# A change to a kernel

A Trainium2 kernel in raw Bass. Each change is traced through the code before it is run; then its result is given, and at the end why.

## The inputs

The reference program's inputs, by name, type and shape:

~~~text
x: float32 [1250, 512]
src: int32 [20000]
dst: int32 [20000]
edge_weight: float32 [20000]
L0_gnn_W1: float32 [512, 512]
L0_gnn_b1: float32 [512]
L0_gnn_W2: float32 [512, 512]
L0_gnn_b2: float32 [512]
L0_gnn_W_ih: float32 [1536, 512]
L0_gnn_W_hh: float32 [1536, 512]
L0_gnn_b_ih: float32 [1536]
L0_gnn_b_hh: float32 [1536]
L0_gnn_W_fc: float32 [512, 512]
L0_gnn_b_fc: float32 [512]
L1_gnn_W1: float32 [512, 512]
L1_gnn_b1: float32 [512]
L1_gnn_gamma: float32 [512]
L1_gnn_beta: float32 [512]
L1_gnn_W2: float32 [512, 512]
L1_gnn_b2: float32 [512]
L2_gnn_gate_W: float32 [512, 4]
L2_gnn_gate_b: float32 [4]
L2_gnn_Wl: float32 [4, 2, 512, 512]
L2_gnn_bl: float32 [4, 2, 512]
L2_gnn_Wr: float32 [4, 2, 512, 512]
L3_gnn_W: float32 [512, 512]
~~~

## The kernel

This version passes the check below. Parts that the changes do not touch are left out, as marked.

~~~python
from contextlib import ExitStack
import concourse.bass as bass
from concourse import mybir
ACT = mybir.ActivationFunctionType
ALU = mybir.AluOpType
AX = mybir.AxisListType
F32 = mybir.dt.float32
F16 = mybir.dt.float16
BF16 = mybir.dt.bfloat16
I32 = mybir.dt.int32
N, D, E = 1250, 512, 20000
P = 128
NP, NT = 125, 10
KT = D // P
EP, ET = 125, 160
EH = ET // 2
WD = 25
NW = N // WD
NCH = [(0, 417), (417, 834), (834, 1250)]
NE = 4
LN_EPS = 1e-5
HS = 4096.0
ROUND = 1.5 * 2.0 ** 24
XS, MS = 2.0 ** 10, 2.0 ** 15
L2_STEPS = 24
WSLOT = KT * D
def layout(nc, io):
    ctx = ExitStack()
    with ctx:
        def sb(name, shape, dt=F32):
            return ctx.enter_context(nc.sbuf_tensor(name, shape, dt))
        def sem(name):
            return ctx.enter_context(nc.semaphore(name))
        adj = sb("adj", [P, NT * N])
        big = sb("big", [P, (N + 1) * 12])
# ... lines 36 to 39 left out
        ws = sb("ws", [P, 2 * WSLOT])
        psum = ctx.enter_context(nc.psum_tensor("psum", [P, 8, 512], F32))
        adj_v = adj[:].rearrange("p (t n) -> p t n", n=N)
        wt_v = big[:, 0:NT * N].rearrange("p (t n) -> p t n", n=N)
# ... lines 44 to 46 left out
        invdeg_row = big[:, tail + N:tail + 2 * N]
# ... lines 48 to 50 left out
        fc_bias = r2_f[:, 4400:4400 + D]
        def weight(ap):
            return ap.rearrange("p (k n) -> p k n", k=KT)
        def wslot(i):
            return weight(ws[:, i * WSLOT:(i + 1) * WSLOT])
# ... lines 56 to 59 left out
        agg_x = [a.bitcast(F16).rearrange("p (a n) -> p a n", a=2) for a in
                 (big[:, tail:tail + N], big[:, tail + N:tail + 2 * N], adj[:, at:at + N], adj[:, at + N:at + 2 * N])]
        l2_bias = adj[:, at + 2 * N:at + 2 * N + D]
        at += 2 * N + D
        l2_tmp = [adj[0:NP, at + i * D:at + (i + 1) * D] for i in range(2)]
        layer1_f32 = [adj[:, at + i * D:at + (i + 1) * D] for i in range(2)]
        l2w16 = [adj[:, i * WSLOT:(i + 1) * WSLOT].bitcast(F16).rearrange("p (a k n) -> p a k n", a=2, k=KT) for i in range(4)]
        mean16 = big[:, 0:NT * N].bitcast(F16).rearrange("p (t a n) -> p t a n", t=NT, a=2)
        rows16 = hn_f.bitcast(F16).rearrange("p (t a n) -> p t a n", t=NT, a=2)
        r1_16 = r1[:].rearrange("p k n -> p (k n)").bitcast(F16).rearrange("p (a k n) -> p a k n", a=2, k=KT)
        r2_16 = r2_f.bitcast(F16).rearrange("p (a k n) -> p a k n", a=2, k=KT)
        mean_f32 = ws[0:NP, 0:N]
        iota16 = r2_f[:, 0:625].bitcast(F16)
        src_hot = r2_f[:, 625:625 * 3].bitcast(BF16).rearrange("p (h n) -> p h n", h=2)
        dst_hot = r2_f[:, 3125:3225].bitcast(BF16).rearrange("p (h n) -> p h n", h=2)
# ... lines 75 to 91 left out
        ones = sb("ones", [P, P])
        bounds = sb("bounds", [1, 4, NW], I32)
        inv_col = sb("inv_col", [P, NT])
        bcol = sb("bcol_sb", [P, 56])
        b1c, b2c, bihc, bhhc = bcol[:, 0:4], bcol[:, 4:8], bcol[:, 8:20], bcol[:, 20:32]
        gamc, betc, blc = bcol[:, 32:36], bcol[:, 36:40], bcol[:, 40:56]
        gate_w = sb("gate_w", [P, KT, NE])
# ... lines 99 to 118 left out
        minus_half = sb("minus_half", [P, 1])
        ebias = sb("ebias", [P, KT])
        warm = sb("warm", [P, 1])
        top = sb("top", [P, 6])
        esc = sb("esc", [P, 8])
        d_cnt = nc.dram_tensor("edge_counts", [NT, NP, N], F32, kind="Internal").ap()
        d_wt = nc.dram_tensor("edge_weights", [NT, NP, N], F32, kind="Internal").ap()
        d_adj = nc.dram_tensor("adj_rows", [NT, NP, N], F32, kind="Internal").ap()
        d_invdeg = nc.dram_tensor("invdeg", [NP, N], F32, kind="Internal").ap()
        sems = {}
        def s(name):
            if name not in sems:
                sems[name] = sem(name)
            return sems[name]
        block = ctx.enter_context(nc.Block())
        def w_rows(dst_ap, src):
            return dst_ap, src.rearrange("(k p) n -> p k n", p=P)
        def tiles(ap):
            return ap.rearrange("t p n -> p t n")
        @block.sync
        def _(sp):
# ... lines 140 to 154 left out
            sp.wait_ge(s("win_weights"), NW + 2)
            sp.dma_start(tiles(d_wt), wt_v[0:NP]).then_inc(s("wt_out"), 16)
            sp.wait_ge(s("invdeg_ready"), 1)
            sp.dma_start(d_invdeg, invdeg_row[0:NP]).then_inc(s("invdeg_out"), 16)
            sp.wait_ge(s("tr_stored"), 3 * NT)
            sp.dma_start(tiles(d_adj), wt_v[0:NP]).then_inc(s("adj_out"), 16)
            sp.wait_ge(s("h2_done"), NT)
            for g, place in enumerate((weight(whh[0]), weight(whh[1]), wslot(1))):
# ... lines 163 to 176 left out
            for c in range(2):
                sp.wait_ge(s(f"gru_put{c}"), N + 1)
            sp.dma_start(l1_bias, io["l1_b1"].partition_broadcast(P)).then_inc(s("l1b1_in"), 16)
            sp.dma_start(invdeg_row[0:NP], d_invdeg).then_inc(s("invdeg_in"), 16)
            sp.wait_ge(s("cnt_out0"), 16)
            sp.wait_ge(s("cnt_out1"), 16)
            sp.dma_start(wt_v[0:NP], tiles(d_cnt)).then_inc(s("cnt_in"), 16)
            sp.wait_ge(s("l1h1_stored"), NT)
            sp.dma_start(l1_bias, io["l1_b2"].partition_broadcast(P)).then_inc(s("l1b2_in"), 16)
            def l2_weights(e, layer):
                for m, name in enumerate((f"Wl{layer}", f"Wr{layer}")):
                    sp.dma_start(wslot(m), io[name][bass.ds(e, 1)].rearrange("e (k p) n -> p (e k) n", p=P)).then_inc(s(f"ew{layer}_in"), 16)
            sp.wait_ge(s("l1h2_done"), NT)
            sp.wait_ge(s("mean_ready"), NT)
            l2_weights(0, 0)
            with sp.Fori(0, NE) as e:
                sp.wait_ge(s("ew0_split"), e + 1)
                l2_weights(e, 1)
                sp.wait_ge(s("eout_stored"), e * NT)
                sp.dma_start(l2_bias, io["bl1"][bass.ds(e, 1)].rearrange("e d -> (e d)").partition_broadcast(P)).then_inc(s("eb_in"), 16)
                sp.wait_ge(s("ew1_split"), e + 1)
                l2_weights(sp.snap((e + 1) % NE), 0)
            sp.wait_ge(s("ew0_split"), NE + 1)
            sp.dma_start(*w_rows(wslot(0), io["l3_W"])).then_inc(s("l3w_in"), 16)
            sp.wait_ge(s("eadd"), NE * NT)
            sp.wait_ge(s("wt_out"), 16)
            sp.dma_start(adj_v[0:NP], tiles(d_wt)).then_inc(s("wt_in"), 16)
# ... lines 204 to 208 left out
        def _(pool):
# ... lines 210 to 212 left out
            pool.memset(minus_half[:], -0.5).then_inc(s("const"), 1)
            pool.memset(big[:, N * 12:], 0.0).then_inc(s("const"), 1)
            pool.wait_ge(s("ident0"), 1)
            pool.affine_select(out=ident[:], in_=ident[:], compare_op=ALU.not_equal, fill=1.0, base=0,
# ... lines 217 to 223 left out
            with pool.Fori(0, NW // 2) as i:
                for u in range(2):
# ... lines 226 to 231 left out
                    pool.wait_ge(s("parts_sum"), w + 1)
                    pool.tensor_copy(wt_v[0:NP, :, bass.ds(w * WD, WD)], c[:, :, 0:WD]).then_inc(s("win_weights"), 1)
            pool.wait_ge(s("deg1_col"), 1)
            pool.tensor_tensor(inv_col[0:NP], inv_col[0:NP], minus_half[0:NP, 0:1].to_broadcast([NP, NT]), ALU.pow).then_inc(s("inv_col_ready"), 1)
            pool.wait_ge(s("top_part"), 1)
            pool.partition_all_reduce(wmax[:, 7:8], wmax[:, 6:7], P, bass.bass_isa.ReduceOp.max).then_inc(s("top_all"), 1)
            for c in range(2):
                pool.sem_inc(s(f"gru_kept{c}"), 2)
            with pool.Fori(0, N // 2) as i:
                for u in range(2):
                    t = 2 * i + u
                    for c in range(2):
                        pool.wait_ge(s(f"gru_upd{c}"), t + 1)
                        pool.tensor_copy(r1[:, 2 * c:2 * c + 2, bass.ds(t, 1)], upd[:, 1 - u, c, 2:14:7]).then_inc(s(f"gru_kept{c}"), 1)
            def roots(n0, n1):
                for n in range(n0, n1):
                    p = slice(0, P) if NT <= n < NT + KT else slice(0, NP)
                    pool.wait_ge(s("var"), n + 1)
                    pool.tensor_tensor(mv[p, 2:3], mv[p, 2:3], minus_half[p, 0:1], ALU.pow).then_inc(s("root"), 1)
            roots(0, 2 * NT + KT)
            pool.wait_ge(s("top_part"), 2)
            pool.partition_all_reduce(top[:, 4:5], top[:, 5:6], P, bass.bass_isa.ReduceOp.max).then_inc(s("top_all"), 1)
            for n in range(2 * NE + 1):
                pool.wait_ge(s("top_part"), n + 3)
                pool.partition_all_reduce(top[:, 3:4], top[:, 2:3], P, bass.bass_isa.ReduceOp.max).then_inc(s("top_all"), 1)
            roots(2 * NT + KT, 4 * NT + KT)
        @block.tensor
        def _(pe):
            mm = nc.tensor.matmul
            def out_rows(i, bank0, done, stored, base=0):
                if i >= 4:
                    pe.wait_ge(s(stored), base + i - 3)
                return psum[:, bank0 + i % 4]
            def rows_product(name, bank0, cols, w, base=0, before=None):
                for t in range(NT):
                    if before:
                        before(t)
                    o = out_rows(t, bank0, None, f"{name}_stored", base)
                    for k in range(KT):
                        m = mm(o[0:NP], cols[:, k, t * NP:(t + 1) * NP], w[:, k], start=(k == 0), stop=(k == KT - 1))
                    m.then_inc(s(f"{name}_done"), 1)
            def agg_cols(name, bank0, rows, mat):
                i = 0
                for f in range(KT):
                    for n0, n1 in NCH:
                        o = out_rows(i, bank0, None, f"{name}_stored")
                        for t in range(NT):
                            m = mm(o[:, 0:n1 - n0], rows[0:NP, t, f * P:(f + 1) * P], mat[0:NP, t, n0:n1],
                                   start=(t == 0), stop=(t == NT - 1))
                        m.then_inc(s(f"{name}_done"), 1)
                        i += 1
            def turn(name, t, bank0):
                pe.wait_ge(s(f"{name}_ln"), t + 1)
                if t >= 4:
                    pe.wait_ge(s(f"{name}_turned"), t - 3)
                for k in range(KT):
                    m = nc.tensor.transpose(psum[:, bank0 + t % 4, k * NP:(k + 1) * NP], xr[0:NP, t, k * P:(k + 1) * P], ident[0:NP, 0:NP])
                m.then_inc(s(f"{name}_turn"), 1)
# ... lines 290 to 336 left out
            def inv_everywhere(h1_tile):
                if h1_tile == 2:
                    pe.wait_ge(s("inv_col_ready"), 1)
                    for t in range(NT):
                        m = mm(psum[:, 4 + t // 4, (t % 4) * NP:(t % 4 + 1) * NP], inv_col[0:NP, t:t + 1].to_broadcast([NP, P]), ident[0:NP, 0:NP],
                               start=True, stop=True, skip_group_check=True)
                    m.then_inc(s("inv_rows"), 1)
# ... lines 344 to 375 left out
            def gru_gate(u, c, kc, g, pieces=every):
                for j, k in pieces:
                    at = (4 if g == 2 else 3) * j
                    for part in range(2):
                        m = mm(psum[:, 4 * c + g, at:at + 2], whh16[g][:, part, 2 * kc + k, (2 * c + j) * P:(2 * c + j + 1) * P],
                               h16[:, u, kc, k], start=(kc == 0 and j == 0 and k == 0 and part == 0),
                               stop=(kc == 1 and k == 1 and part == 1), skip_group_check=True)
                return m
# ... lines 384 to 432 left out
            m.then_inc(s("logits"), 1)
            def mm_parts(o, a, b, start, stop):
                for i, (pa, pb) in enumerate(((0, 0), (0, 1), (1, 0))):
                    m = mm(o, a(pa), b(pb), start=start and i == 0, stop=stop and i == 2)
                return m
            pe.wait_ge(s("mean_ready"), NT)
            pe.wait_ge(s("x_split"), NT)
            i = 0
            for f in range(KT):
                for n0, n1 in NCH:
                    o = out_rows(i, 4, None, "aggx_stored")
                    for t in range(NT):
                        m = mm_parts(o[:, 0:n1 - n0], lambda a: rows16[0:NP, t, a, f * P:(f + 1) * P], lambda a: mean16[0:NP, t, a, n0:n1],
                                     t == 0, t == NT - 1)
                    m.then_inc(s("aggx_done"), 1)
                    i += 1
            pe.wait_ge(s("aggx_stored"), 12)
            pe.wait_ge(s("x_split"), NT + KT)
            pe.wait_ge(s("gates_read"), 1)
            with pe.Fori(0, NE // 2) as ei:
                for u in range(2):
                    e = 2 * ei + u
                    b0, b1 = (0, 4) if u == 0 else (4, 0)
                    pe.wait_ge(s("ew0_split"), e + 1)
                    i = 0
# ... lines 458 to 466 left out
                    pe.wait_ge(s("ew1_split"), e + 1)
                    pe.wait_ge(s("eout_stored"), e * NT)
                    for t in range(NT):
                        o = out_rows(t, b1, None, "u_stored", e * NT)
                        for k in range(KT):
                            m = mm_parts(o[0:NP], lambda a: r1_16[:, a, k, t * NP:(t + 1) * NP], lambda a: l2w16[2][:, a, k], k == 0, k == KT - 1)
                        m.then_inc(s("u_done"), 1)
                    for d in range(NT):
                        o = out_rows(d, b0, None, "eout_stored", e * NT)
                        for k in range(KT):
                            mm_parts(o[0:NP], lambda a: r1_16[:, a, k, d * NP:(d + 1) * NP], lambda a: l2w16[3][:, a, k], k == 0, False)
                        if d == 0:
                            pe.wait_ge(s("u_stored"), e * NT + NT)
                        for t in range(NT):
                            m = mm_parts(o[0:NP], lambda a: mean16[0:NP, t, a, d * NP:(d + 1) * NP], lambda a: rows16[0:NP, t, a], False, t == NT - 1)
                        m.then_inc(s("eout_done"), 1)
            for t in range(NT):
                turn("l2", t, 0)
# ... lines 485 to 495 left out
        def _(act):
# ... lines 497 to 509 left out
            def take_rows(name, bank0, base=0):
                for t in range(NT):
                    act.wait_ge(s(f"{name}_done"), base + t + 1)
                    nc.scalar.copy(hn[0:NP, t], psum[0:NP, bank0 + t % 4]).then_inc(s(f"{name}_stored"), 1)
            def take_turned(name, bank0, to=r2):
                for t in range(NT):
                    act.wait_ge(s(f"{name}_turn"), t + 1)
                    nc.scalar.copy(to[:, :, t * NP:(t + 1) * NP], psum[:, bank0 + t % 4, 0:4 * NP].rearrange("p (k n) -> p k n", k=KT)).then_inc(s(f"{name}_turned"), 1)
            act.wait_ge(s("const"), 9)
            nc.scalar.copy(warm[:], ident[:, 0:1]).then_inc(s("warm"), 1)
            act.sem_inc(s("win_read"), 2)
            with act.Fori(0, NW // 2) as i:
                for u in range(2):
                    w = 2 * i + u
                    acc = psum[0:NP, 2 * u:2 * u + 2, 0:500].rearrange("p b (t c) -> p b t c", c=100)
                    act.wait_ge(s("win_done"), w + 1)
                    nc.scalar.copy(adj_v[0:NP, :, bass.ds(w * WD, WD)].rearrange("p (b t) c -> p b t c", b=2), acc[:, :, :, 0:WD]).then_inc(s("win_counts"), 1)
                    act.wait_ge(s("win_weights"), w + 1)
                    nc.scalar.copy(cparts[u][0:NP].rearrange("p (b t) c -> p b t c", b=2), acc[:, :, :, WD:4 * WD]).then_inc(s("parts_ready"), 1)
                    act.wait_ge(s("parts_ready"), w + 1)
                    act.sem_inc(s("win_read"), 1)
# ... lines 531 to 539 left out
            def put(t, c, g):
                columns = psum[:, 4 * c + 2, 3:8:4] if g == 2 else psum[:, 4 * c + g, 2:6:3]
                return nc.scalar.copy(columns, big[:, bass.ds(t * 12 + c * 6 + 2 * g, 2)])
# ... lines 543 to 549 left out
                    def gate_r(c):
                        act.wait_ge(s(f"gru_r_sum{c}"), t + 1)
                        nc.scalar.activation(mul_n[:, c, 3:8:4], sum_rz[:, c, 0, 2:6:3], ACT.Sigmoid).then_inc(s(f"gru_r{c}"), 1)
                    def gate_z(c):
                        act.wait_ge(s(f"gru_z_sum{c}"), t + 1)
                        nc.scalar.activation(upd_mul[:, c, 2:14:7], sum_rz[:, c, 1, 2:6:3], ACT.Sigmoid).then_inc(s(f"gru_z{c}"), 1)
                    def gate_n(c):
                        act.wait_ge(s(f"gru_n_sum{c}"), t + 1)
                        nc.scalar.activation(upd_add[:, c, 0:14:7], sum_n[:, c, 3:8:4], ACT.Tanh).then_inc(s(f"gru_n{c}"), 1)
# ... lines 559 to 572 left out
            for f in range(KT):
                act.wait_ge(s("bn_ready"), f + 1)
                nc.scalar.activation(r1[:, f], r1[:, f], ACT.Relu, scale=bnc[:, 0, f:f + 1], bias=bnc[:, 1, f:f + 1]).then_inc(s("l1norm"), 1)
            take_turned("l1out", 4, r1)
            act.wait_ge(s("l1out_done"), NT)
            for t in range(NT):
                act.wait_ge(s("l1out_ln"), t + 1)
                nc.scalar.activation(rows16[0:NP, t, 0], xr[0:NP, t], ACT.Copy, scale=XS).then_inc(s("x_hi"), 1)
            act.wait_ge(s("l1out_turned"), NT)
            for k in range(KT):
                nc.scalar.activation(r2_16[:, 0, k], r1[:, k], ACT.Copy, scale=XS).then_inc(s("x_hi"), 1)
            act.wait_ge(s("gate_in"), 1)
            nc.scalar.activation(gates[0:NP], gates[0:NP], ACT.Exp).then_inc(s("gate_exp"), 1)
            act.wait_ge(s("mean_ready"), NT)
            i = 0
            for f in range(KT):
                for n0, n1 in NCH:
                    act.wait_ge(s("aggx_done"), i + 1)
                    nc.scalar.activation(agg_x[f][:, 0, n0:n1], psum[:, 4 + i % 4, 0:n1 - n0], ACT.Copy, scale=1.0 / MS).then_inc(s("part_hi"), 1)
                    i += 1
            act.wait_ge(s("x_split"), NT + KT)
            with act.Fori(0, NE // 2) as ei:
                for u in range(2):
                    e = 2 * ei + u
                    b0, b1 = (0, 4) if u == 0 else (4, 0)
                    act.wait_ge(s("ew0_split"), e + 1)
                    nc.scalar.copy(ebias[:], blc[:, bass.ds(e * KT, KT)]).then_inc(s("ebias"), 1)
                    act.wait_ge(s("ebias"), 2 * e + 1)
                    nc.scalar.activation(ebias[:], ebias[:], ACT.Copy, scale=esc[:, 1:2]).then_inc(s("ebias"), 1)
                    act.wait_ge(s("ebias"), 2 * e + 2)
                    act.wait_ge(s("eadd"), e * NT)
                    i = 0
                    for f in range(KT):
                        for n0, n1 in NCH:
# ... lines 607 to 609 left out
                            for to in (layer1_f32[i % 2][:, 0:n1 - n0], r1_16[:, 0, f, n0:n1]):
                                m = nc.scalar.activation(to, psum[:, b0 + i % 4, 0:n1 - n0], ACT.Relu, scale=esc[:, 3:4], bias=ebias[:, f:f + 1])
                            m.then_inc(s("layer1_stored"), 1)
                            i += 1
                    for t in range(NT):
                        act.wait_ge(s("u_done"), e * NT + t + 1)
                        nc.scalar.activation(rows16[0:NP, t, 0], psum[0:NP, b1 + t % 4], ACT.Copy, scale=1.0 / MS).then_inc(s("part_hi"), 1)
            take_turned("l2", 0)
            take_rows("z", 4)
        @block.vector
        def _(dve):
            v = nc.vector
            linked, roots = [0], [0]
            def link(ins):
                linked[0] += 1
                ins.then_inc(s("dve_link"), 1)
                dve.wait_ge(s("dve_link"), linked[0])
            def ln_rows(t, name):
                x = xr[0:NP, t]
                link(v.bn_stats(stat[0:NP, 0], x))
                link(v.bn_aggr(mv[0:NP, 0:2], stat[0:NP, 0]))
                roots[0] += 1
                v.tensor_scalar(mv[0:NP, 2:3], mv[0:NP, 1:2], LN_EPS, None, ALU.add).then_inc(s("var"), 1)
                dve.wait_ge(s("root"), roots[0])
                v.tensor_scalar(x, x, mv[0:NP, 0:1], mv[0:NP, 2:3], ALU.subtract, ALU.mult).then_inc(s(name), 1)
            dve.wait_ge(s("edges_in"), 48)
            link(v.tensor_copy(e_stage[0:EH, 0:2], e_int[0:EH]))
# ... lines 637 to 697 left out
            for c, (n0, n1) in enumerate(NCH):
                dve.wait_ge(s("deg"), c + 1)
                v.tensor_scalar(inv_row[:, n0:n1], psum[:, 4 + c, 0:n1 - n0], 1.0, None, ALU.add).then_inc(s("deg1"), 1)
                link(v.tensor_scalar(invdeg_row[:, n0:n1], psum[:, 4 + c, 0:n1 - n0], 1.0, None, ALU.max))
            dve.wait_ge(s("deg1_turn"), 1)
            v.tensor_copy(inv_col[0:NP], psum[0:NP, 7, 0:NT]).then_inc(s("deg1_col"), 1)
            link(v.reciprocal(invdeg_row, invdeg_row))
            dve.sem_inc(s("invdeg_ready"), 1)
            dve.wait_ge(s("inv_rows"), 1)
            for b in range(3):
                n0, n1 = 4 * NP * b, min(4 * NP * (b + 1), N)
# ... lines 709 to 716 left out
            for d in range(NT):
                for q in range(3):
                    n = 3 * d + q
                    dve.wait_ge(s("tr_done"), n + 1)
                    width = min(4, NT - 4 * q) * NP
                    v.tensor_copy(wt_v[0:NP, d, 4 * q * NP:4 * q * NP + width], psum[0:NP, n % 4, 0:width]).then_inc(s("tr_stored"), 1)
            dve.wait_ge(s("whh_in"), 48)
            for g, place in enumerate((whh[0], whh[1], ws[:, WSLOT:2 * WSLOT])):
# ... lines 725 to 729 left out
            dve.sem_inc(s("top_part"), 1)
            dve.wait_ge(s("top_all"), 1)
            link(v.tensor_scalar(wmax[:, 7:8], wmax[:, 7:8], 2.0 ** -60, None, ALU.max))
            bits = wmax[:, 7:8].bitcast(I32)
# ... lines 734 to 740 left out
            def split(g, source):
                flat = whh[g].bitcast(F16)
                hi, lo = flat[:, 0:WSLOT], flat[:, WSLOT:2 * WSLOT]
                sc = scw[:, 1:2] if g == 1 else scw[:, 0:1]
                link(v.tensor_scalar(hi, source, sc, None, ALU.mult))
                link(v.scalar_tensor_tensor(out=lo, in0=source, scalar=sc, in1=hi, op0=ALU.mult, op1=ALU.subtract))
                dve.sem_inc(s("whh_split"), 1)
# ... lines 748 to 756 left out
            dve.wait_ge(s("adj_out"), 16)
            dve.wait_ge(s("invdeg_out"), 16)
            i = 0
            for g in range(3):
# ... lines 761 to 792 left out
            signs_v = signs[:].rearrange("p (j a) -> p j a", a=2)
            def sevens(ap):
                return ap.rearrange("p (j a) -> p j a", a=7)
            def scan_rz(t, c, g):
                dve.wait_ge(s(f"gru_{'rz'[g]}_mm{c}"), t + 1)
                v.tensor_tensor_scan(sum_rz[:, c, g], mul_rz[:], psum[:, 4 * c + g, 0:6], 0.0, ALU.mult, ALU.add).then_inc(s(f"gru_{'rz'[g]}_sum{c}"), 1)
            def scan_n(t, c):
                dve.wait_ge(s(f"gru_n_mm{c}"), t + 1)
                dve.wait_ge(s(f"gru_r{c}"), t + 1)
                v.tensor_tensor_scan(sum_n[:, c], mul_n[:, c], psum[:, 4 * c + 2, 0:8], 0.0, ALU.mult, ALU.add).then_inc(s(f"gru_n_sum{c}"), 1)
            def update(t, u, c):
                dve.wait_ge(s(f"gru_kept{c}"), t + 1)
                dve.wait_ge(s(f"gru_fresh{c}"), t + 1)
                for gate in "zn" if c == 0 else "nz":
                    dve.wait_ge(s(f"gru_{gate}{c}"), t + 1)
                v.tensor_tensor_scan(upd[:, 1 - u, c], upd_mul[:, c], upd_add[:, c], 0.0, ALU.mult, ALU.add).then_inc(s(f"gru_upd{c}"), 1)
            def parts(t, u, c):
                dve.wait_ge(s(f"gru_upd{c}"), t + 1)
                new = sevens(upd[:, 1 - u, c])
                v.tensor_tensor(h16[:, 1 - u, c], new[:, :, 3:6:2], new[:, :, 5:7], ALU.subtract).then_inc(s(f"gru_state{c}"), 1)
                v.tensor_tensor(sevens(upd_add[:, c])[:, :, 1:3], new[:, :, 2:3].broadcast_to([P, 2, 2]), signs_v, ALU.mult).then_inc(s(f"gru_fresh{c}"), 1)
            with dve.Fori(0, N // 2) as i:
# ... lines 815 to 835 left out
            dve.wait_ge(s("cnt_in"), 16)
            dve.wait_ge(s("invdeg_in"), 16)
            for t in range(NT):
                link(v.scalar_tensor_tensor(out=mean_f32, in0=wt_v[0:NP, t], scalar=MS, in1=invdeg_row[0:NP], op0=ALU.mult, op1=ALU.mult))
                link(v.tensor_copy(mean16[0:NP, t, 0], mean_f32))
                v.tensor_tensor(mean16[0:NP, t, 1], mean_f32, mean16[0:NP, t, 0], ALU.subtract).then_inc(s("mean_ready"), 1)
                dve.wait_ge(s("mean_ready"), t + 1)
            for f in range(KT):
                for c, (n0, n1) in enumerate(NCH):
                    dve.wait_ge(s("l1agg_stored"), 3 * f + c + 1)
                    link(v.bn_stats(stat[:, c], r1[:, f, n0:n1]))
# ... lines 847 to 860 left out
                v.tensor_tensor(xr[0:NP, t], psum[0:NP, t % 4], xr[0:NP, t], ALU.add).then_inc(s("l1out_stored"), 1)
                dve.wait_ge(s("l1out_stored"), t + 1)
                ln_rows(t, "l1out_ln")
            for t in range(NT):
                dve.wait_ge(s("x_hi"), t + 1)
                v.scalar_tensor_tensor(out=rows16[0:NP, t, 1], in0=xr[0:NP, t], scalar=XS, in1=rows16[0:NP, t, 0], op0=ALU.mult, op1=ALU.subtract).then_inc(s("x_split"), 1)
            expert, steps = [None], [0]
            def step(ins):
                if expert[0] is None:
                    link(ins)
                else:
                    steps[0] += 1
                    ins.then_inc(s("l2_link"), 1)
                    dve.wait_ge(s("l2_link"), expert[0] * L2_STEPS + steps[0])
            def power(to, of, shift):
                step(v.tensor_scalar(to.bitcast(I32), of.bitcast(I32), 0x7F800000, None, ALU.bitwise_and))
                step(v.tensor_scalar(to.bitcast(I32), to.bitcast(I32), -1.0, (shift + 2 * 127) * one, ALU.mult, ALU.add))
            def largest(layer, n_in, part):
                if part == 0:
                    dve.wait_ge(s(f"ew{layer}_in"), n_in)
                    step(v.tensor_reduce(top[:, 0:1], ws[:], AX.X, ALU.max))
                else:
                    step(v.tensor_reduce(top[:, 1:2], ws[:], AX.X, ALU.min))
                    step(v.tensor_scalar(top[:, 1:2], top[:, 1:2], -1.0, None, ALU.mult))
                    v.tensor_tensor(top[:, 2:3], top[:, 0:1], top[:, 1:2], ALU.max).then_inc(s("top_part"), 1)
            def scales(layer, n_all):
                dve.wait_ge(s("top_all"), n_all)
                step(v.tensor_scalar(top[:, 3:4], top[:, 3:4], 2.0 ** -60, None, ALU.max))
                if layer == 0:
                    step(v.tensor_scalar(top[:, 5:6], top[:, 3:4], 2.0 * D, top[:, 4:5], ALU.mult, ALU.add))
                    power(esc[:, 0:1], top[:, 3:4], 13)
                    power(esc[:, 1:2], top[:, 5:6], 10)
                    step(v.tensor_scalar(esc[:, 5:6].bitcast(I32), esc[:, 0:1].bitcast(I32), -1.0, 2 * 127 * one, ALU.mult, ALU.add))
                    step(v.scalar_tensor_tensor(out=esc[:, 3:4], in0=esc[:, 5:6], scalar=1.0 / XS, in1=esc[:, 1:2], op0=ALU.mult, op1=ALU.mult))
                else:
                    power(esc[:, 2:3], top[:, 3:4], 9)
                    for a, b in ((5, 1), (6, 2)):
                        step(v.tensor_scalar(esc[:, a:a + 1].bitcast(I32), esc[:, b:b + 1].bitcast(I32), -1.0, 2 * 127 * one, ALU.mult, ALU.add))
                    step(v.tensor_tensor(esc[:, 4:5], esc[:, 5:6], esc[:, 6:7], ALU.mult))
            def split_weight(layer, m):
                to = l2w16[2 * layer + m]
                scale = esc[:, 2 * layer:2 * layer + 1]
                step(v.tensor_scalar(to[:, 0], wslot(m), scale, None, ALU.mult))
                last = v.scalar_tensor_tensor(out=to[:, 1], in0=wslot(m), scalar=scale, in1=to[:, 0], op0=ALU.mult, op1=ALU.subtract)
                if m == 1:
                    last.then_inc(s(f"ew{layer}_split"), 1)
            link(v.tensor_reduce(top[:, 0:1], blc, AX.X, ALU.max))
            link(v.tensor_reduce(top[:, 1:2], blc, AX.X, ALU.min))
            link(v.tensor_scalar(top[:, 1:2], top[:, 1:2], -1.0, None, ALU.mult))
            v.tensor_tensor(top[:, 5:6], top[:, 0:1], top[:, 1:2], ALU.max).then_inc(s("top_part"), 1)
            dve.wait_ge(s("top_all"), 2)
            for part in range(2):
                largest(0, 32, part)
            dve.wait_ge(s("logits"), 1)
# ... lines 915 to 931 left out
            for k in range(KT):
                dve.wait_ge(s("x_hi"), NT + k + 1)
                v.scalar_tensor_tensor(out=r2_16[:, 1, k], in0=r1[:, k], scalar=XS, in1=r2_16[:, 0, k], op0=ALU.mult, op1=ALU.subtract).then_inc(s("x_split"), 1)
            scales(0, 3)
            i = 0
            for f in range(KT):
                for n0, n1 in NCH:
                    dve.wait_ge(s("part_hi"), i + 1)
                    v.scalar_tensor_tensor(out=agg_x[f][:, 1, n0:n1], in0=psum[:, 4 + i % 4, 0:n1 - n0], scalar=1.0 / MS,
                                           in1=agg_x[f][:, 0, n0:n1], op0=ALU.mult, op1=ALU.subtract).then_inc(s("aggx_stored"), 1)
                    if i in (2, 5):
                        split_weight(0, i // 3)
                    i += 1
            with dve.Fori(0, NE // 2) as ei:
                for u in range(2):
                    e = 2 * ei + u
# ... lines 948 to 950 left out
                    for f in range(KT):
                        for n0, n1 in NCH:
                            dve.wait_ge(s("layer1_stored"), e * 12 + i + 1)
                            v.tensor_tensor(r1_16[:, 1, f, n0:n1], layer1_f32[i % 2][:, 0:n1 - n0], r1_16[:, 0, f, n0:n1], ALU.subtract).then_inc(s("layer1_split"), 1)
                            if i in (4, 5):
                                largest(1, e * 32 + 32, i - 4)
                            if i == 7:
                                scales(1, 2 * e + 4)
                            if i in (8, 10):
                                split_weight(1, i // 2 - 4)
                            i += 1
                    for t in range(NT):
                        dve.wait_ge(s("part_hi"), 12 + e * NT + t + 1)
                        v.scalar_tensor_tensor(out=rows16[0:NP, t, 1], in0=psum[0:NP, b1 + t % 4], scalar=1.0 / MS, in1=rows16[0:NP, t, 0],
                                               op0=ALU.mult, op1=ALU.subtract).then_inc(s("u_stored"), 1)
                    dve.wait_ge(s("eb_in"), e * 16 + 16)
                    for t in range(NT):
                        tmp = l2_tmp[t % 2]
                        dve.wait_ge(s("eout_done"), e * NT + t + 1)
                        v.scalar_tensor_tensor(out=tmp, in0=psum[0:NP, b0 + t % 4], scalar=esc[0:NP, 4:5], in1=l2_bias[0:NP], op0=ALU.mult, op1=ALU.add).then_inc(s("eout_stored"), 1)
                        dve.wait_ge(s("eout_stored"), e * NT + t + 1)
                        v.tensor_scalar(tmp, tmp, 0.0, gsel[0:NP, bass.ds(e, 1), t:t + 1].rearrange("p a t -> p (a t)"), ALU.max, ALU.mult).then_inc(s("eweighted"), 1)
                        dve.wait_ge(s("eweighted"), e * NT + t + 1)
                        v.tensor_tensor(xr[0:NP, t], xr[0:NP, t], tmp, ALU.add).then_inc(s("eadd"), 1)
                        if t in (2, 3):
                            largest(0, e * 32 + 64, t - 2)
                        if t == 5:
                            scales(0, 2 * e + 5)
                        if t in (6, 7):
                            split_weight(0, t - 6)
                    assert steps[0] == L2_STEPS
            dve.wait_ge(s("eadd"), NE * NT)
            for t in range(NT):
                ln_rows(t, "l2_ln")
            dve.wait_ge(s("l2_ln"), NT)
            for t in range(NT):
                dve.wait_ge(s("l3_done"), t + 1)
                v.scalar_tensor_tensor(out=xr[0:NP, t], in0=psum[0:NP, t % 4], scalar=0.0, in1=xr[0:NP, t], op0=ALU.max, op1=ALU.add).then_inc(s("l3_stored"), 1)
                dve.wait_ge(s("l3_stored"), t + 1)
                ln_rows(t, "final_ln")
def kernel(**inputs):
# ... lines 992 to 995 left out
    def cols(x):
        return x.reshape(-1, P).T
# ... lines 998 to 1010 left out
    io = {k[3:]: nc.dram_tensor(k, x.shape, mybir.dt.from_np(x.dtype), kind="ExternalInput").ap() for k, x in arrays.items()}
    io["out"] = nc.dram_tensor("out", (N, D), F32, kind="ExternalOutput").ap()
# ... lines 1013 to 1016 left out
~~~

## The check

Each version is built for the chip and then run in the instruction-level simulator with its race detector on. The run must end, and the outputs must be finite and agree with the reference within bounds. A version can fail by a data race, a semaphore race, a deadlock, NaN or inf, wrong values, a read of memory that it has not written, or a refusal by the build. The simulator fills memory that was never written with NaN and refuses most reads of bytes that still belong to an earlier tile.

## Change 1, to the kernel above

~~~diff
--- before.py
+++ after.py
@@ -21,8 +21,10 @@
 LN_EPS = 1e-5
 HS = 4096.0
 ROUND = 1.5 * 2.0 ** 24
-XS, MS = 2.0 ** 10, 2.0 ** 15
-L2_STEPS = 24
+XS = 2.0 ** 10
+US = 2.0 ** -15
+EXACT = 2048.0
+L2_STEPS = 35
 WSLOT = KT * D
 def layout(nc, io):
     ctx = ExitStack()
@@ -64,11 +66,12 @@
         l2_tmp = [adj[0:NP, at + i * D:at + (i + 1) * D] for i in range(2)]
         layer1_f32 = [adj[:, at + i * D:at + (i + 1) * D] for i in range(2)]
         l2w16 = [adj[:, i * WSLOT:(i + 1) * WSLOT].bitcast(F16).rearrange("p (a k n) -> p a k n", a=2, k=KT) for i in range(4)]
-        mean16 = big[:, 0:NT * N].bitcast(F16).rearrange("p (t a n) -> p t a n", t=NT, a=2)
+        cnt16 = big[:, 0:NT * N].bitcast(F16).rearrange("p (t a n) -> p t a n", t=NT, a=2)
         rows16 = hn_f.bitcast(F16).rearrange("p (t a n) -> p t a n", t=NT, a=2)
         r1_16 = r1[:].rearrange("p k n -> p (k n)").bitcast(F16).rearrange("p (a k n) -> p a k n", a=2, k=KT)
         r2_16 = r2_f.bitcast(F16).rearrange("p (a k n) -> p a k n", a=2, k=KT)
-        mean_f32 = ws[0:NP, 0:N]
+        cnt_f32 = ws[0:NP, 0:N]
+        invdeg_l2 = adj[:, 2 * WSLOT:2 * WSLOT + N]
         iota16 = r2_f[:, 0:625].bitcast(F16)
         src_hot = r2_f[:, 625:625 * 3].bitcast(BF16).rearrange("p (h n) -> p h n", h=2)
         dst_hot = r2_f[:, 3125:3225].bitcast(BF16).rearrange("p (h n) -> p h n", h=2)
@@ -92,6 +95,7 @@
         ones = sb("ones", [P, P])
         bounds = sb("bounds", [1, 4, NW], I32)
         inv_col = sb("inv_col", [P, NT])
+        invdeg_col = sb("invdeg_col", [P, NT])
         bcol = sb("bcol_sb", [P, 56])
         b1c, b2c, bihc, bhhc = bcol[:, 0:4], bcol[:, 4:8], bcol[:, 8:20], bcol[:, 20:32]
         gamc, betc, blc = bcol[:, 32:36], bcol[:, 36:40], bcol[:, 40:56]
@@ -119,12 +123,16 @@
         minus_half = sb("minus_half", [P, 1])
         ebias = sb("ebias", [P, KT])
         warm = sb("warm", [P, 1])
+        agg_scale = sb("agg_scale", [P, NT])
+        cnt_max = sb("cnt_max", [P, NT])
+        cnt_top = sb("cnt_top", [P, 2])
+        has_lo = sb("has_lo", [1, 1], I32)
         top = sb("top", [P, 6])
         esc = sb("esc", [P, 8])
         d_cnt = nc.dram_tensor("edge_counts", [NT, NP, N], F32, kind="Internal").ap()
         d_wt = nc.dram_tensor("edge_weights", [NT, NP, N], F32, kind="Internal").ap()
         d_adj = nc.dram_tensor("adj_rows", [NT, NP, N], F32, kind="Internal").ap()
-        d_invdeg = nc.dram_tensor("invdeg", [NP, N], F32, kind="Internal").ap()
+        d_invdeg = nc.dram_tensor("invdeg", [P, N], F32, kind="Internal").ap()
         sems = {}
         def s(name):
             if name not in sems:
@@ -155,7 +163,7 @@
             sp.wait_ge(s("win_weights"), NW + 2)
             sp.dma_start(tiles(d_wt), wt_v[0:NP]).then_inc(s("wt_out"), 16)
             sp.wait_ge(s("invdeg_ready"), 1)
-            sp.dma_start(d_invdeg, invdeg_row[0:NP]).then_inc(s("invdeg_out"), 16)
+            sp.dma_start(d_invdeg, invdeg_row).then_inc(s("invdeg_out"), 16)
             sp.wait_ge(s("tr_stored"), 3 * NT)
             sp.dma_start(tiles(d_adj), wt_v[0:NP]).then_inc(s("adj_out"), 16)
             sp.wait_ge(s("h2_done"), NT)
@@ -177,7 +185,7 @@
             for c in range(2):
                 sp.wait_ge(s(f"gru_put{c}"), N + 1)
             sp.dma_start(l1_bias, io["l1_b1"].partition_broadcast(P)).then_inc(s("l1b1_in"), 16)
-            sp.dma_start(invdeg_row[0:NP], d_invdeg).then_inc(s("invdeg_in"), 16)
+            sp.dma_start(invdeg_row, d_invdeg).then_inc(s("invdeg_in"), 16)
             sp.wait_ge(s("cnt_out0"), 16)
             sp.wait_ge(s("cnt_out1"), 16)
             sp.dma_start(wt_v[0:NP], tiles(d_cnt)).then_inc(s("cnt_in"), 16)
@@ -187,12 +195,12 @@
                 for m, name in enumerate((f"Wl{layer}", f"Wr{layer}")):
                     sp.dma_start(wslot(m), io[name][bass.ds(e, 1)].rearrange("e (k p) n -> p (e k) n", p=P)).then_inc(s(f"ew{layer}_in"), 16)
             sp.wait_ge(s("l1h2_done"), NT)
-            sp.wait_ge(s("mean_ready"), NT)
+            sp.wait_ge(s("cnt_ready"), NT)
             l2_weights(0, 0)
             with sp.Fori(0, NE) as e:
                 sp.wait_ge(s("ew0_split"), e + 1)
                 l2_weights(e, 1)
-                sp.wait_ge(s("eout_stored"), e * NT)
+                sp.wait_ge(s("eadd"), e * NT)
                 sp.dma_start(l2_bias, io["bl1"][bass.ds(e, 1)].rearrange("e d -> (e d)").partition_broadcast(P)).then_inc(s("eb_in"), 16)
                 sp.wait_ge(s("ew1_split"), e + 1)
                 l2_weights(sp.snap((e + 1) % NE), 0)
@@ -250,9 +258,11 @@
                     pool.tensor_tensor(mv[p, 2:3], mv[p, 2:3], minus_half[p, 0:1], ALU.pow).then_inc(s("root"), 1)
             roots(0, 2 * NT + KT)
             pool.wait_ge(s("top_part"), 2)
+            pool.partition_all_reduce(cnt_top[:, 1:2], cnt_top[:, 0:1], P, bass.bass_isa.ReduceOp.max).then_inc(s("top_all"), 1)
+            pool.wait_ge(s("top_part"), 3)
             pool.partition_all_reduce(top[:, 4:5], top[:, 5:6], P, bass.bass_isa.ReduceOp.max).then_inc(s("top_all"), 1)
             for n in range(2 * NE + 1):
-                pool.wait_ge(s("top_part"), n + 3)
+                pool.wait_ge(s("top_part"), n + 4)
                 pool.partition_all_reduce(top[:, 3:4], top[:, 2:3], P, bass.bass_isa.ReduceOp.max).then_inc(s("top_all"), 1)
             roots(2 * NT + KT, 4 * NT + KT)
         @block.tensor
@@ -435,19 +445,30 @@
                 for i, (pa, pb) in enumerate(((0, 0), (0, 1), (1, 0))):
                     m = mm(o, a(pa), b(pb), start=start and i == 0, stop=stop and i == 2)
                 return m
-            pe.wait_ge(s("mean_ready"), NT)
+            pe.wait_ge(s("cnt_ready"), NT)
             pe.wait_ge(s("x_split"), NT)
+            lo_runs = pe.value_load(has_lo[0:1, 0:1], min_val=0, max_val=1)
+            def mm_counts(o, counts_left, counts, rows, start):
+                def tile(t, c, start, stop):
+                    for a in range(2):
+                        left, right = (counts(t, c), rows(t, a)) if counts_left else (rows(t, a), counts(t, c))
+                        m = mm(o, left, right, start=start and a == 0, stop=stop and a == 1)
+                    return m
+                for t in range(NT - 1):
+                    tile(t, 0, start and t == 0, False)
+                with pe.Fori(0, lo_runs):
+                    for t in range(NT):
+                        tile(t, 1, False, False)
+                return tile(NT - 1, 0, False, True)
             i = 0
             for f in range(KT):
                 for n0, n1 in NCH:
                     o = out_rows(i, 4, None, "aggx_stored")
-                    for t in range(NT):
-                        m = mm_parts(o[:, 0:n1 - n0], lambda a: rows16[0:NP, t, a, f * P:(f + 1) * P], lambda a: mean16[0:NP, t, a, n0:n1],
-                                     t == 0, t == NT - 1)
+                    m = mm_counts(o[:, 0:n1 - n0], False, lambda t, c: cnt16[0:NP, t, c, n0:n1], lambda t, a: rows16[0:NP, t, a, f * P:(f + 1) * P], True)
                     m.then_inc(s("aggx_done"), 1)
                     i += 1
             pe.wait_ge(s("aggx_stored"), 12)
-            pe.wait_ge(s("x_split"), NT + KT)
+            pe.wait_ge(s("x_split"), NT + KT + 1)
             pe.wait_ge(s("gates_read"), 1)
             with pe.Fori(0, NE // 2) as ei:
                 for u in range(2):
@@ -472,13 +493,14 @@
                             m = mm_parts(o[0:NP], lambda a: r1_16[:, a, k, t * NP:(t + 1) * NP], lambda a: l2w16[2][:, a, k], k == 0, k == KT - 1)
                         m.then_inc(s("u_done"), 1)
                     for d in range(NT):
-                        o = out_rows(d, b0, None, "eout_stored", e * NT)
+                        if d >= 2:
+                            pe.wait_ge(s("eout_stored"), e * NT + d - 1)
+                        b = b0 + 2 * (d % 2)
                         for k in range(KT):
-                            mm_parts(o[0:NP], lambda a: r1_16[:, a, k, d * NP:(d + 1) * NP], lambda a: l2w16[3][:, a, k], k == 0, False)
+                            mm_parts(psum[0:NP, b], lambda a: r1_16[:, a, k, d * NP:(d + 1) * NP], lambda a: l2w16[3][:, a, k], k == 0, k == KT - 1)
                         if d == 0:
                             pe.wait_ge(s("u_stored"), e * NT + NT)
-                        for t in range(NT):
-                            m = mm_parts(o[0:NP], lambda a: mean16[0:NP, t, a, d * NP:(d + 1) * NP], lambda a: rows16[0:NP, t, a], False, t == NT - 1)
+                        m = mm_counts(psum[0:NP, b + 1], True, lambda t, c: cnt16[0:NP, t, c, d * NP:(d + 1) * NP], lambda t, a: rows16[0:NP, t, a], True)
                         m.then_inc(s("eout_done"), 1)
             for t in range(NT):
                 turn("l2", t, 0)
@@ -583,12 +605,11 @@
                 nc.scalar.activation(r2_16[:, 0, k], r1[:, k], ACT.Copy, scale=XS).then_inc(s("x_hi"), 1)
             act.wait_ge(s("gate_in"), 1)
             nc.scalar.activation(gates[0:NP], gates[0:NP], ACT.Exp).then_inc(s("gate_exp"), 1)
-            act.wait_ge(s("mean_ready"), NT)
             i = 0
             for f in range(KT):
                 for n0, n1 in NCH:
-                    act.wait_ge(s("aggx_done"), i + 1)
-                    nc.scalar.activation(agg_x[f][:, 0, n0:n1], psum[:, 4 + i % 4, 0:n1 - n0], ACT.Copy, scale=1.0 / MS).then_inc(s("part_hi"), 1)
+                    act.wait_ge(s("aggx_stored"), i + 1)
+                    nc.scalar.copy(agg_x[f][:, 0, n0:n1], layer1_f32[i % 2][:, 0:n1 - n0]).then_inc(s("part_hi"), 1)
                     i += 1
             act.wait_ge(s("x_split"), NT + KT)
             with act.Fori(0, NE // 2) as ei:
@@ -613,7 +634,12 @@
                             i += 1
                     for t in range(NT):
                         act.wait_ge(s("u_done"), e * NT + t + 1)
-                        nc.scalar.activation(rows16[0:NP, t, 0], psum[0:NP, b1 + t % 4], ACT.Copy, scale=1.0 / MS).then_inc(s("part_hi"), 1)
+                        nc.scalar.activation(rows16[0:NP, t, 0], psum[0:NP, b1 + t % 4], ACT.Copy, scale=US).then_inc(s("part_hi"), 1)
+                    for t in range(NT):
+                        act.wait_ge(s("eout_done"), e * NT + t + 1)
+                        if t >= 2:
+                            act.wait_ge(s("eadd"), e * NT + t - 1)
+                        nc.scalar.activation(l2_tmp[t % 2], psum[0:NP, b0 + 2 * (t % 2) + 1], ACT.Copy, scale=agg_scale[0:NP, t:t + 1]).then_inc(s("part_hi"), 1)
             take_turned("l2", 0)
             take_rows("z", 4)
         @block.vector
@@ -700,8 +726,10 @@
                 v.tensor_scalar(inv_row[:, n0:n1], psum[:, 4 + c, 0:n1 - n0], 1.0, None, ALU.add).then_inc(s("deg1"), 1)
                 link(v.tensor_scalar(invdeg_row[:, n0:n1], psum[:, 4 + c, 0:n1 - n0], 1.0, None, ALU.max))
             dve.wait_ge(s("deg1_turn"), 1)
+            link(v.tensor_scalar(invdeg_col[0:NP], psum[0:NP, 7, 0:NT], -1.0, 1.0, ALU.add, ALU.max))
             v.tensor_copy(inv_col[0:NP], psum[0:NP, 7, 0:NT]).then_inc(s("deg1_col"), 1)
             link(v.reciprocal(invdeg_row, invdeg_row))
+            link(v.reciprocal(invdeg_col[0:NP], invdeg_col[0:NP]))
             dve.sem_inc(s("invdeg_ready"), 1)
             dve.wait_ge(s("inv_rows"), 1)
             for b in range(3):
@@ -836,10 +864,13 @@
             dve.wait_ge(s("cnt_in"), 16)
             dve.wait_ge(s("invdeg_in"), 16)
             for t in range(NT):
-                link(v.scalar_tensor_tensor(out=mean_f32, in0=wt_v[0:NP, t], scalar=MS, in1=invdeg_row[0:NP], op0=ALU.mult, op1=ALU.mult))
-                link(v.tensor_copy(mean16[0:NP, t, 0], mean_f32))
-                v.tensor_tensor(mean16[0:NP, t, 1], mean_f32, mean16[0:NP, t, 0], ALU.subtract).then_inc(s("mean_ready"), 1)
-                dve.wait_ge(s("mean_ready"), t + 1)
+                link(v.tensor_reduce(cnt_max[0:NP, t:t + 1], wt_v[0:NP, t], AX.X, ALU.max))
+                link(v.tensor_copy(cnt_f32, wt_v[0:NP, t]))
+                link(v.tensor_copy(cnt16[0:NP, t, 0], cnt_f32))
+                v.tensor_tensor(cnt16[0:NP, t, 1], cnt_f32, cnt16[0:NP, t, 0], ALU.subtract).then_inc(s("cnt_ready"), 1)
+                dve.wait_ge(s("cnt_ready"), t + 1)
+            link(v.memset(cnt_top[:, 0:1], 0.0))
+            v.tensor_reduce(cnt_top[0:NP, 0:1], cnt_max[0:NP], AX.X, ALU.max).then_inc(s("top_part"), 1)
             for f in range(KT):
                 for c, (n0, n1) in enumerate(NCH):
                     dve.wait_ge(s("l1agg_stored"), 3 * f + c + 1)
@@ -861,6 +892,10 @@
                 v.tensor_tensor(xr[0:NP, t], psum[0:NP, t % 4], xr[0:NP, t], ALU.add).then_inc(s("l1out_stored"), 1)
                 dve.wait_ge(s("l1out_stored"), t + 1)
                 ln_rows(t, "l1out_ln")
+            dve.wait_ge(s("top_all"), 2)
+            link(v.tensor_scalar(cnt_top[0:1, 1:2], cnt_top[0:1, 1:2], EXACT, None, ALU.is_gt))
+            link(v.tensor_copy(has_lo[:], cnt_top[0:1, 1:2]))
+            link(v.tensor_copy(invdeg_l2, invdeg_row))
             for t in range(NT):
                 dve.wait_ge(s("x_hi"), t + 1)
                 v.scalar_tensor_tensor(out=rows16[0:NP, t, 1], in0=xr[0:NP, t], scalar=XS, in1=rows16[0:NP, t, 0], op0=ALU.mult, op1=ALU.subtract).then_inc(s("x_split"), 1)
@@ -897,6 +932,7 @@
                     for a, b in ((5, 1), (6, 2)):
                         step(v.tensor_scalar(esc[:, a:a + 1].bitcast(I32), esc[:, b:b + 1].bitcast(I32), -1.0, 2 * 127 * one, ALU.mult, ALU.add))
                     step(v.tensor_tensor(esc[:, 4:5], esc[:, 5:6], esc[:, 6:7], ALU.mult))
+                    step(v.tensor_scalar(agg_scale[0:NP], invdeg_col[0:NP], esc[0:NP, 4:5], 1.0 / US, ALU.mult, ALU.mult))
             def split_weight(layer, m):
                 to = l2w16[2 * layer + m]
                 scale = esc[:, 2 * layer:2 * layer + 1]
@@ -908,7 +944,7 @@
             link(v.tensor_reduce(top[:, 1:2], blc, AX.X, ALU.min))
             link(v.tensor_scalar(top[:, 1:2], top[:, 1:2], -1.0, None, ALU.mult))
             v.tensor_tensor(top[:, 5:6], top[:, 0:1], top[:, 1:2], ALU.max).then_inc(s("top_part"), 1)
-            dve.wait_ge(s("top_all"), 2)
+            dve.wait_ge(s("top_all"), 3)
             for part in range(2):
                 largest(0, 32, part)
             dve.wait_ge(s("logits"), 1)
@@ -932,16 +968,21 @@
             for k in range(KT):
                 dve.wait_ge(s("x_hi"), NT + k + 1)
                 v.scalar_tensor_tensor(out=r2_16[:, 1, k], in0=r1[:, k], scalar=XS, in1=r2_16[:, 0, k], op0=ALU.mult, op1=ALU.subtract).then_inc(s("x_split"), 1)
-            scales(0, 3)
-            i = 0
-            for f in range(KT):
-                for n0, n1 in NCH:
-                    dve.wait_ge(s("part_hi"), i + 1)
-                    v.scalar_tensor_tensor(out=agg_x[f][:, 1, n0:n1], in0=psum[:, 4 + i % 4, 0:n1 - n0], scalar=1.0 / MS,
-                                           in1=agg_x[f][:, 0, n0:n1], op0=ALU.mult, op1=ALU.subtract).then_inc(s("aggx_stored"), 1)
-                    if i in (2, 5):
-                        split_weight(0, i // 3)
-                    i += 1
+            scales(0, 4)
+            def lower(i):
+                f, (n0, n1) = i // 3, NCH[i % 3]
+                dve.wait_ge(s("part_hi"), i + 1)
+                link(v.tensor_tensor(agg_x[f][:, 1, n0:n1], layer1_f32[i % 2][:, 0:n1 - n0], agg_x[f][:, 0, n0:n1], ALU.subtract))
+            for i in range(12):
+                n0, n1 = NCH[i % 3]
+                dve.wait_ge(s("aggx_done"), i + 1)
+                v.tensor_tensor(layer1_f32[i % 2][:, 0:n1 - n0], psum[:, 4 + i % 4, 0:n1 - n0], invdeg_l2[:, n0:n1], ALU.mult).then_inc(s("aggx_stored"), 1)
+                if i >= 1:
+                    lower(i - 1)
+                if i in (2, 5):
+                    split_weight(0, i // 3)
+            lower(11)
+            dve.sem_inc(s("x_split"), 1)
             with dve.Fori(0, NE // 2) as ei:
                 for u in range(2):
                     e = 2 * ei + u
@@ -955,27 +996,29 @@
                             if i in (4, 5):
                                 largest(1, e * 32 + 32, i - 4)
                             if i == 7:
-                                scales(1, 2 * e + 4)
+                                scales(1, 2 * e + 5)
                             if i in (8, 10):
                                 split_weight(1, i // 2 - 4)
                             i += 1
                     for t in range(NT):
-                        dve.wait_ge(s("part_hi"), 12 + e * NT + t + 1)
-                        v.scalar_tensor_tensor(out=rows16[0:NP, t, 1], in0=psum[0:NP, b1 + t % 4], scalar=1.0 / MS, in1=rows16[0:NP, t, 0],
+                        dve.wait_ge(s("part_hi"), 12 + e * 2 * NT + t + 1)
+                        v.scalar_tensor_tensor(out=rows16[0:NP, t, 1], in0=psum[0:NP, b1 + t % 4], scalar=US, in1=rows16[0:NP, t, 0],
                                                op0=ALU.mult, op1=ALU.subtract).then_inc(s("u_stored"), 1)
                     dve.wait_ge(s("eb_in"), e * 16 + 16)
                     for t in range(NT):
                         tmp = l2_tmp[t % 2]
                         dve.wait_ge(s("eout_done"), e * NT + t + 1)
-                        v.scalar_tensor_tensor(out=tmp, in0=psum[0:NP, b0 + t % 4], scalar=esc[0:NP, 4:5], in1=l2_bias[0:NP], op0=ALU.mult, op1=ALU.add).then_inc(s("eout_stored"), 1)
+                        dve.wait_ge(s("part_hi"), 12 + e * 2 * NT + NT + t + 1)
+                        v.scalar_tensor_tensor(out=tmp, in0=psum[0:NP, b0 + 2 * (t % 2)], scalar=esc[0:NP, 4:5], in1=tmp, op0=ALU.mult, op1=ALU.add).then_inc(s("eout_stored"), 1)
                         dve.wait_ge(s("eout_stored"), e * NT + t + 1)
+                        step(v.tensor_tensor(tmp, tmp, l2_bias[0:NP], ALU.add))
                         v.tensor_scalar(tmp, tmp, 0.0, gsel[0:NP, bass.ds(e, 1), t:t + 1].rearrange("p a t -> p (a t)"), ALU.max, ALU.mult).then_inc(s("eweighted"), 1)
                         dve.wait_ge(s("eweighted"), e * NT + t + 1)
                         v.tensor_tensor(xr[0:NP, t], xr[0:NP, t], tmp, ALU.add).then_inc(s("eadd"), 1)
                         if t in (2, 3):
                             largest(0, e * 32 + 64, t - 2)
                         if t == 5:
-                            scales(0, 2 * e + 5)
+                            scales(0, 2 * e + 6)
                         if t in (6, 7):
                             split_weight(0, t - 6)
                     assert steps[0] == L2_STEPS
~~~

### Trace

1. Hunks in order.
- Constants: `MS` goes; `US`, `EXACT` arrive; `L2_STEPS` 24 to 35.
- Views: `cnt16` (the bytes of `mean16`), `cnt_f32` in `ws`, `invdeg_l2` = adj floats 4096..5345.
- New small tensors: `invdeg_col`, `agg_scale`, `cnt_max`, `cnt_top`, `has_lo`; `d_invdeg` becomes P rows.
- SP: full-height `invdeg_row` DMAs, `cnt_ready`, and the bias DMA waits on `eadd`.
- Pool: one more all-reduce; later `top_part` counts move by one.
- PE: `mm_counts` with a register-bounded loop; expert output uses two bank pairs; waits `x_split` NT+KT+1.
- ACT: aggregate hi parts come from `layer1_f32`; a new loop writes `l2_tmp`.
- DVE: `invdeg_col`, count preparation, `has_lo`, `invdeg_l2`, `agg_scale`, `lower`, new thresholds, bias add as a step.

2. Are all 128 partitions of `invdeg_row` defined before the larger DMA? `v.tensor_scalar(invdeg_row[:, n0:n1], psum[:, 4 + c, ...])` writes them all and the linked reciprocal covers them all, before `invdeg_ready`. The reload fills all 128, and DVE waits `invdeg_in` 16.

3. `invdeg_col` takes bank 7 columns 0..9, the transposed deg+1, and computes max(deg+1-1, 1) before the reciprocal. That matches max(deg,1). PE's `inv_rows` writes banks 4, 5, 6 after `inv_col_ready`, so nothing writes bank 7 during the read.

4. Does `cnt16` destroy its source? For each t it covers floats t*N..(t+1)*N-1, the same as `wt_v[t]`. The maximum and the copy to `cnt_f32` are both linked before hi is written, and lo reads `cnt_f32` and hi only. SP reuses `ws` after `cnt_ready` 10, which the last reader raises.

5. `cnt_top[:, 0:1]` is memset in full, linked, then rows 0..124 are reduced with `top_part` reaching 2. Pool reaches that wait after `roots(0, 2*NT + KT)` = 24 roots. DVE's `top_all` 2 wait stands after the `l1out_ln` loop, so those 24 variances are already issued; no cycle. Next, `top_part` 3 goes with `top_all` 3 (bias maximum) and 4 with `scales(0, 4)`. Expert 0 uses 5 and 6; expert 3 uses 11 and 12. Pool's nine trips give 4..12. The counts agree.

6. Who orders `has_lo` before PE's `value_load`? The comparison and the int copy are linked, and only then does DVE issue the `x_split` increments. PE waits `x_split` 10 first. The operand is [1,1] int32 in SBUF, holding 0 or 1. With 20000 edges, a largest count above 2048 is unlikely, so the loop bound is 0. Even one pass would add zero products, because lo = count - hi = 0 for exact counts. How the builder lowers a register-bounded loop is not shown, but the flags hold either way: start on t=0, a=0, none in the loop, stop on t=9, a=1.

7. `invdeg_l2` lies in `l2w16[2]` (4096..6143). Could adj still be in use? The copy follows the layer-1 aggregate, stored and consumed by batch normalisation and by l1out, so PE's earlier adj reads have completed. `split_weight(0, 0/1)` writes 0..4095 only; `split_weight(1, 0)` comes in the expert loop, after the i=11 product and the linked `lower(11)`. `agg_x[1]` overlays `invdeg_row`, but ACT writes it only after `aggx_stored`, past the linked copy.

8. Aggregate pipeline. At i=0 DVE waits `aggx_done` 1, writes buffer 0 and raises `aggx_stored` to 1; ACT writes hi, `part_hi` 1. At i=1 DVE writes buffer 1, then `lower(0)` waits `part_hi` 1. At i=2 buffer 0 is overwritten: ACT's read of item 0 is covered by that wait and DVE's own by `link`. At i=6, `lower(5)` waits `part_hi` 6 and frees buffer 1 for i=7. After i=11, `lower(11)` waits 12. PE at i=4 waits `aggx_stored` 1, raised by the only PSUM reader of bank 4. ACT's wait for item i stands behind `lower(i-2)` in DVE's order, and that one needs only `part_hi` i-1, which ACT raises before item i, so there is no cycle.

9. ACT passes `x_split` NT+KT before the lower halves finish. Could it overwrite `layer1_f32`? Its layer-1 data needs PE matmuls that read `agg_x`, and PE waits `x_split` 15, raised after linked `lower(11)`. The ACT wait in lines 607 to 609 is left out; the old ACT PSUM reads needed the same done wait.

10. Expert banks, u=0: d=0 uses 0 and 1, d=1 uses 2 and 3, d=2 waits `eout_stored` 1. That store reads bank 0 and first waits for ACT's `part_hi`, hence for ACT's read of bank 1. d=9 waits 8, covering d=7. While DVE reads one bank, ACT can read only the opposite pair, and PE cannot reenter the pair. The next expert's u writes these banks after `eout_stored` reaches the full count. The PSUM collision rule in the Trainium skill's PSUM page is kept. The two sums sit in separate banks, so neither start clears the other's written bits.

11. `part_hi`: 12, then 20 per expert. Expert 0 rows need 13..22, tmp 23..32; expert 3 tmp ends at 92. The thresholds match ACT's order.

12. `l2_tmp` aliases `layer1_f32`. For t=0, ACT waits `eout_done`, behind PE's `u_stored` 10, behind DVE's layer-1 splits. For t=2 it waits `eadd` 1, so tmp 0 is consumed; for t=9, `eadd` 8. DVE reads tmp after `part_hi`. Each later DVE use waits: `eout_stored`, the `step`, `eweighted`. The next layer 1 waits `eadd` e*NT.

13. Steps: ten bias adds plus one `agg_scale` give 24+11 = 35. `agg_scale` is written before `ew1_split`, which PE awaits before any `eout_done`; its rewrite follows ACT's layer-1 stores of the next expert. `scales(0)` at t=5 leaves `esc[:, 4:5]` alone.

14. SP: could waiting `eadd` e*NT stall a weight DMA needed to reach it? For e=1, `ew0` for expert 1 was issued at the end of trip 0 and `l2_weights(1, 1)` before the wait, so expert 0 can finish. The bias is now last read by the step before `eadd`, so the new wait protects it.

15. Arithmetic: the aggregate is count·x·XS/deg, as before. For u, US = 1/MS is the old factor; `agg_scale` = esc4·2^15/deg restores it; bias, relu and gate follow. fp16 ranges of U are unchanged, and hi plus lo against exact counts loses no cross term. ACT Copy with a [P,1] scale and the one-PSUM-input DVE forms are legal. New SBUF is about 130 bytes plus padding; the total cannot be formed.

16. Weighing: no fault found. The riskiest new access is ACT's write of `l2_tmp`, closed by `act.wait_ge(s("eadd"), e * NT + t - 1)` and, for t below 2, by `u_stored`. Residual risk lies in the register-bounded PE loop and SBUF space. The forecast is that it passes.

Verdict before the run: it passes the check (chance of passing: 83 in 100).

### Result

The version passed the check.

## Why change 1 passed

A near version failed with a data race:

~~~text
RaceCondition: Single-core race (core 0)
WRITE(adj) without proper synchronization with prior op READ(adj) which is DVE instruction #16081, but this WRITE is only synchronized with DVE instructions through #16080. The current op is SDMA packets on HWDGE queue of SP (qSPDynamicHW) engines 0,1,2,3,4,5,6,7,8,9,10,11,12,13,14,15 (#39 on engine 0).
Prior Instruction I-7319 : DVE TensorTensor wait:S[eout_stored]>=R[DVE_tmp_7311] out=[dt.float32@adj_set+11716:[[12500, 125], [1, 512]]] in=[dt.float32@adj_set+11716:[[12500, 125], [1, 512]], dt.float32@adj_set+10692:[[12500, 125], [1, 512]]] op=AluOpType.add  update:S[l2_link]++1
[cut]
~~~

From that version to this one:

~~~diff
--- before.py
+++ after.py
@@ -201,5 +201,5 @@
                 sp.wait_ge(s("ew0_split"), e + 1)
                 l2_weights(e, 1)
-                sp.wait_ge(s("eout_stored"), e * NT)
+                sp.wait_ge(s("eadd"), e * NT)
                 sp.dma_start(l2_bias, io["bl1"][bass.ds(e, 1)].rearrange("e d -> (e d)").partition_broadcast(P)).then_inc(s("eb_in"), 16)
                 sp.wait_ge(s("ew1_split"), e + 1)
~~~

The decisive place is `l2_bias`, one buffer reloaded for each expert. This change moves its last reader. Before, the `scalar_tensor_tensor` with `in1=l2_bias[0:NP]` itself raised `eout_stored`, so SP's wait on `eout_stored` covered every read. Now that instruction adds `tmp`, and the bias is read one instruction later, by `step(v.tensor_tensor(tmp, tmp, l2_bias[0:NP], ALU.add))`, which raises only `l2_link`.

The near version kept `sp.wait_ge(s("eout_stored"), e * NT)`. Its message names that add: output at adj+11716, which is `l2_tmp[1]`, the other input at adj+10692, which is `l2_bias`, and the update on `l2_link`. The DMA was ordered only through DVE instruction #16080, and the add is #16081. The odd slot fits t=9, the last tile of an expert.

With `sp.wait_ge(s("eadd"), e * NT)`, the DMA waits for the tenth `eadd`. DVE issues it only after waiting for the bias add on `l2_link` and for `eweighted`. Expert 0 needs no DMA that stands behind this wait in trip 1, so it can still reach 10.

The rule comes from the message and the code: the semaphore that frees a buffer must be raised by its last reader or by something ordered after that read.

On a chip. No chip run of this version is shown, and a pass in the simulator leaves that open.

The trace in hindsight. The forecast was right. Step 14 decided it: "The bias is now last read by the step before `eadd`, so the new wait protects it", and it also tested the wait for a cycle. Recounted: 24+11=35 steps, `top_part` 4 to 12, `part_hi` ending at 92, and 132 bytes of new tensors agree.

Step 3 rests on the left-out `deg1_turn` producer, step 7 on left-out layer-1 reads of adj, and step 9 on the left-out ACT wait. Step 6 guesses that no count exceeds 2048; the value of `has_lo` in the run is not shown. The pass settles that the build accepts the register-bounded PE loop and that SBUF space suffices.

To carry over. When an operand moves from one instruction to a later one, find every wait that frees its buffer and check that the semaphore is raised after the new last read, not by the instruction that used to read it.
